# A change to a kernel

A Trainium2 kernel in Tile for eight cores. Each change is traced through the code before it is run; then its result is given, and at the end why.

## The inputs

From the reference program:

~~~python
kernel_name = 'mk_decoder_postln_d1_seqx_r4_f5e23c'
~~~

The reference program's inputs, by name, type and shape, before any split over the cores:

~~~text
x: bfloat16 [2, 1024, 256]
ctx_1024: bfloat16 [2, 77, 256]
mask_Bx1xSxS2_fk0: bfloat16 [2, 1, 1024, 77]
L0_attn_Wq: bfloat16 [256, 256]
L0_attn_bq: bfloat16 [256]
L0_attn_Wk: bfloat16 [256, 256]
L0_attn_bk: bfloat16 [256]
L0_attn_Wv: bfloat16 [256, 256]
L0_attn_bv: bfloat16 [256]
L0_attn_Wp: bfloat16 [256, 256]
L0_attn_bp: bfloat16 [256]
L0_xattn_Wq: bfloat16 [256, 256]
L0_xattn_bq: bfloat16 [256]
L0_xattn_Wk: bfloat16 [256, 256]
L0_xattn_bk: bfloat16 [256]
L0_xattn_Wv: bfloat16 [256, 256]
L0_xattn_bv: bfloat16 [256]
L0_xattn_Wo: bfloat16 [256, 256]
L0_xattn_bo: bfloat16 [256]
L0_ffn_Wg: bfloat16 [256, 8]
L0_ffn_W1: bfloat16 [8, 256, 512]
L0_ffn_b1: bfloat16 [8, 512]
L0_ffn_W2: bfloat16 [8, 512, 256]
L0_ffn_b2: bfloat16 [8, 256]
~~~

## The kernel

This version passes the check below. Lines that stand in the diff are not repeated here, as marked.

~~~python
import math
import concourse.bass as bass
import concourse.tile as tile
from concourse import mybir
from concourse.masks import make_identity
from concourse.kernels.custom_comms.mesh import tile_mesh_allgather_device
BF = mybir.dt.bfloat16
F32 = mybir.dt.float32
ALU = mybir.AluOpType
ACTF = mybir.ActivationFunctionType
AX = mybir.AxisListType
PSUM = bass.MemoryType.PSUM
EPS = 1e-5
def input_shard_spec():
    return {
        "x": ("core_a", None, None),
        "ctx_1024": ("core_a", None, None),
        "mask_Bx1xSxS2_fk0": ("core_a", None, ("core_b", "hbm"), None),
    }
def kernel(tc, ins, outs):
    nc = tc.nc
    x, ctx, msk = ins["x"], ins["ctx_1024"], ins["mask_Bx1xSxS2_fk0"]
    out = outs[0]
    from contextlib import ExitStack
# ... lines 25 to 53 stand in the diff
        ctxs = ctile([77, 256], BF, "ctxs")
        nc.sync.dma_start(out=ctxs[:], in_=ctx[0])
        ms = ctile([128, 2, 77], BF, "ms")
        nc.sync.dma_start(out=ms[:], in_=msk[0, 0].rearrange("(p j) k -> p j k", j=2))
        wg = ctile([128, 2, 8], BF, "wg")
        nc.sync.dma_start(out=wg[:], in_=ins["L0_ffn_Wg"].rearrange("(cb p) e -> p cb e", p=128))
        b2 = ctile([8, 256], BF, "b2")
        nc.sync.dma_start(out=b2[:], in_=ins["L0_ffn_b2"][:, :])
# ... lines 62 to 74 stand in the diff
        nc.gpsimd.affine_select(out=hmask[:], in_=hmask[:], pattern=[[16, 8]], compare_op=ALU.is_ge, fill=0.0, base=15, channel_multiplier=-1)
        hmaskf = ctile([128, 8, 128], BF, "hmaskf")
# ... lines 77 to 327 stand in the diff
~~~

## The check

Each version is built for the chip and then run in the instruction-level simulator with its race detector on. The run must end, and the outputs must be finite and agree with the reference within bounds. A version can fail by a data race, a semaphore race, a deadlock, NaN or inf, wrong values, a read of memory that it has not written, or a refusal by the build. The simulator fills memory that was never written with NaN and refuses most reads of bytes that still belong to an earlier tile. Tile gives a tile its slot at its first write; tiles of one tag take their slots in the order in which the code first writes them, while other ready work may be reordered; a deadlock over slots is found when the kernel is built. The race detector takes semaphore waits and drains, with what follows from them, as order. Queue order serves between TensorE's matmuls and transposes, except in the row-tile case below; on another engine it does not order a compute instruction's write after an earlier compute instruction's read, whatever the distance. It also counts as data races, when nothing orders them, two engines on one PSUM bank and 32-partition quadrant, reads included; two matmuls from different row tiles of one tiling mode into one bank and quadrant; and two Pool instructions in which different Q7 cores both read or both write the same 16 partitions, the cores being counted from each operand's start partition. A wait on an engine's compute instruction covers its earlier compute instructions. Most reads of SBUF or PSUM bytes last written under another tensor's name are refused, padding included.

## Change 1, to the kernel above

~~~diff
--- before.py
+++ after.py
@@ -25,29 +25,48 @@
     with ExitStack() as es:
         cpool = es.enter_context(tc.tile_pool(name="const", bufs=1))
         wpool = es.enter_context(tc.tile_pool(name="work", bufs=2))
-        ppool = es.enter_context(tc.tile_pool(name="pexp", bufs=4))
+        ppool = es.enter_context(tc.tile_pool(name="pexp", bufs=6))
         scps = es.enter_context(tc.tile_pool(name="scps", bufs=2, space=PSUM))
-        mmps = es.enter_context(tc.tile_pool(name="mmps", bufs=2, space=PSUM))
-        yps_pool = es.enter_context(tc.tile_pool(name="yps", bufs=2, space=PSUM))
+        mmps = es.enter_context(tc.tile_pool(name="mmps", bufs=3, space=PSUM))
+        yps_pool = es.enter_context(tc.tile_pool(name="yps", bufs=1, space=PSUM))
         def ctile(shape, dt, name):
             return cpool.tile(shape, dt, name=name, tag=name)
-        pid = nc.sync.partition_id()
-        X = ctile([128, 8, 256], BF, "X")
-        nc.sync.dma_start(out=X[:], in_=x[0].rearrange("(p j) c -> p j c", j=8))
+        def mm_bf(shape, name="tp"):
+            return mmps.tile(shape, BF, name=name, tag="mm")
+        def mm_f(shape, name="mmf"):
+            return mmps.tile(shape, F32, name=name, tag="mm")
+        vcopy = nc.vector.tensor_copy
+        acopy = nc.scalar.copy
+        dummy = ctile([128, 512], BF, "dummy")
+        nc.vector.memset(dummy[:].bitcast(mybir.dt.uint32), 0)
+        for _ in range(2):
+            dps = scps.tile([128, 2, 512], F32, name="sc", tag="sc")
+            for i in range(4):
+                nc.tensor.matmul(dps[:, i % 2, :], lhsT=dummy[:, 0:128], rhs=dummy[:], start=True, stop=True)
         W = {}
         def loadw(eng, key, name):
             W[name] = ctile([128, 2, 256], BF, "W_" + name)
             eng.dma_start(out=W[name][:], in_=ins[key].rearrange("(ob p) c -> p ob c", p=128))
+        xT = ctile([128, 2, 8, 128], BF, "xT")
+        for cb in range(2):
+            nc.sync.dma_start(out=xT[:, cb].rearrange("p a b -> p (a b)"), in_=x[0][:, cb * 128:(cb + 1) * 128], transpose=True)
         loadw(nc.scalar, "L0_attn_Wk", "k")
+        loadw(nc.scalar, "L0_attn_Wq", "q")
+        pid = nc.gpsimd.partition_id()
         xo = ctile([128, 2, 256], BF, "xo")
         base = (pid % 4) * 256
-        nc.sync.dma_start(out=xo[:], in_=x[0, bass.ds(base, 256), :].rearrange("(p j) c -> p j c", j=2))
-        loadw(nc.scalar, "L0_attn_Wq", "q")
-        loadw(nc.sync, "L0_attn_Wv", "v")
+        nc.gpsimd.dma_start(out=xo[:], in_=x[0, bass.ds(base, 256), :].rearrange("(p j) c -> p j c", j=2))
+        ident = ctile([128, 128], BF, "ident")
+        make_identity(nc, ident[:])
+        loadw(nc.scalar, "L0_attn_Wv", "v")
         brow = ctile([44, 128], BF, "brow")
-        for i, k in enumerate(["L0_attn_bq", "L0_attn_bk", "L0_attn_bv", "L0_xattn_bq", "L0_xattn_bk", "L0_xattn_bv"]):
-            nc.gpsimd.dma_start(out=brow[2 * i:2 * i + 2, :], in_=ins[k].rearrange("(r p) -> r p", p=128))
-        nc.gpsimd.dma_start(out=brow[12:44, :], in_=ins["L0_ffn_b1"].rearrange("e (hb p) -> (e hb) p", p=128))
+        def lb(i, k):
+            nc.sync.dma_start(out=brow[2 * i:2 * i + 2, :], in_=ins[k].rearrange("(r p) -> r p", p=128))
+        lb(0, "L0_attn_bq")
+        lb(1, "L0_attn_bk")
+        for i, k in enumerate(["L0_attn_bv", "L0_xattn_bq", "L0_xattn_bk", "L0_xattn_bv"]):
+            lb(2 + i, k)
+        nc.sync.dma_start(out=brow[12:44, :], in_=ins["L0_ffn_b1"].rearrange("e (hb p) -> (e hb) p", p=128))
         loadw(nc.sync, "L0_attn_Wp", "p")
         for n in "qkvo":
             loadw(nc.sync, "L0_xattn_W" + n, "x" + n)
@@ -62,13 +81,11 @@
         bpr = ctile([128, 2, 256], BF, "bpr")
         nc.sync.dma_start(out=bpr[:, 0, :], in_=ins["L0_attn_bp"][:].partition_broadcast(128))
         nc.sync.dma_start(out=bpr[:, 1, :], in_=ins["L0_xattn_bo"][:].partition_broadcast(128))
-        w1 = ctile([128, 8, 2, 512], BF, "w1")
-        w2 = ctile([128, 8, 4, 256], BF, "w2")
+        w1 = [ctile([128, 2, 512], BF, f"w1_{e}") for e in range(8)]
+        w2 = [ctile([128, 4, 256], BF, f"w2_{e}") for e in range(8)]
         for e in range(8):
-            nc.sync.dma_start(out=w1[:, e], in_=ins["L0_ffn_W1"][e].rearrange("(cb p) h -> p cb h", p=128))
-            nc.sync.dma_start(out=w2[:, e], in_=ins["L0_ffn_W2"][e].rearrange("(hb p) d -> p hb d", p=128))
-        ident = ctile([128, 128], BF, "ident")
-        make_identity(nc, ident[:])
+            nc.sync.dma_start(out=w1[e][:], in_=ins["L0_ffn_W1"][e].rearrange("(cb p) h -> p cb h", p=128))
+            nc.sync.dma_start(out=w2[e][:], in_=ins["L0_ffn_W2"][e].rearrange("(hb p) d -> p hb d", p=128))
         hmask = ctile([128, 8], BF, "hmask")
         nc.gpsimd.memset(hmask[:], 1.0)
         nc.gpsimd.affine_select(out=hmask[:], in_=hmask[:], pattern=[[-16, 8]], compare_op=ALU.is_ge, fill=0.0, base=0, channel_multiplier=1)
@@ -77,251 +94,337 @@
         nc.gpsimd.tensor_copy(hmaskf[:], hmask[:].unsqueeze(2).to_broadcast([128, 8, 128]))
         nhalf = ctile([128, 1], F32, "nhalf")
         nc.gpsimd.memset(nhalf[:], -0.5)
-        def mm_bf(shape, name="tp"):
-            return mmps.tile(shape, BF, name=name, tag="mm")
-        def mm_f(shape, name="mmf"):
-            return mmps.tile(shape, F32, name=name, tag="mm")
+        V = [ctile([128, 16, 17], BF, f"V{j}") for j in range(8)]
+        for j in range(8):
+            nc.gpsimd.memset(V[j][:, :, 16:17], 1.0)
         def transpose_blocks(dst, srcs, eng, kp=128):
             ps = mm_bf([128, len(srcs), kp + kp % 2])
             for i, s in enumerate(srcs):
                 nc.tensor.transpose(ps[:, i, :kp], s, ident[:kp, :kp])
             eng(dst, ps[:, :, :kp])
-        vcopy = nc.vector.tensor_copy
-        acopy = nc.scalar.copy
-        sg, alpha, wT = {}, {}, {}
-        def prep_bin(n):
-            sg[n] = ctile([128, 2, 256], BF, "sg_" + n)
-            nc.scalar.activation(sg[n][:], W[n][:], ACTF.Sign)
-            alpha[n] = ctile([128, 2], F32, "alpha_" + n)
-            nc.vector.tensor_reduce(alpha[n][:], W[n][:], op=ALU.add, axis=AX.X, apply_absolute_value=True)
-            sc = {"q": 0.25 / 256.0}.get(n, 1.0 / 256.0)
-            nc.vector.tensor_scalar(alpha[n][:], alpha[n][:], sc, None, ALU.mult)
-            src = sg[n]
-            if n in "vp":
-                src = ctile([128, 2, 256], BF, "sb_" + n)
-                for ob in range(2):
-                    nc.vector.tensor_scalar(src[:, ob], sg[n][:, ob], alpha[n][:, ob:ob + 1], None, ALU.mult)
-            return src
+        def flat(ap):
+            return ap.rearrange("p b o -> p (b o)")
+        asum, wT = {}, {}
         def prep_T(n, src, eng):
             wT[n] = ctile([128, 2, 2, 128], BF, "wT_" + n)
             transpose_blocks(wT[n][:].rearrange("p a b o -> p (a b) o"),
                              [src[:, ob, cb * 128:(cb + 1) * 128] for cb in range(2) for ob in range(2)], eng)
-        bT = ctile([128, 44], F32, "bT")
-        bTps = mm_bf([128, 44])
-        nc.tensor.transpose(bTps[:], brow[:], ident[:44, :44])
-        vcopy(bT[:], bTps[:])
-        bqs = ctile([128, 4], F32, "bqs")
-        nc.vector.tensor_scalar(bqs[:, 0:2], bT[:, 0:2], 0.25, None, ALU.mult)
-        nc.vector.tensor_scalar(bqs[:, 2:4], bT[:, 6:8], 0.25, None, ALU.mult)
-        xT = ctile([128, 2, 8, 128], BF, "xT")
-        for cb in range(2):
-            for jh in range(2):
-                transpose_blocks(xT[:, cb, jh * 4:(jh + 1) * 4, :],
-                                 [X[:, jh * 4 + j, cb * 128:(cb + 1) * 128] for j in range(4)], vcopy)
-        prep_T("k", prep_bin("k"), vcopy)
-        KT = ctile([128, 2, 1024], BF, "KT")
-        for G in range(2):
-            for nh in range(2):
-                ps = mm_f([128, 512])
-                for cb in range(2):
-                    nc.tensor.matmul(ps[:], lhsT=wT["k"][:, cb, G, :], rhs=xT[:, cb, nh * 4:(nh + 1) * 4, :].rearrange("p a b -> p (a b)"),
-                                     start=cb == 0, stop=cb == 1)
-                nc.vector.tensor_scalar(KT[:, G, nh * 512:(nh + 1) * 512], ps[:], alpha["k"][:, G:G + 1], bT[:, 2 + G:3 + G], ALU.mult, ALU.add)
-        prep_T("q", prep_bin("q"), vcopy)
+        def scaled(f):
+            return lambda o, i: nc.vector.tensor_scalar(o, i, f, None, ALU.mult)
+        def sign_of(n):
+            sg = ctile([128, 2, 256], BF, "sg_" + n)
+            nc.scalar.activation(sg[:], W[n][:], ACTF.Sign)
+            return sg
+        def abs_rows(n):
+            asum[n] = ctile([128, 2], F32, "asum_" + n)
+            nc.vector.tensor_reduce(asum[n][:], W[n][:], op=ALU.add, axis=AX.X, apply_absolute_value=True)
+        def scale_rows(n, sg):
+            sb = ctile([128, 2, 256], BF, "sb_" + n)
+            for ob in range(2):
+                nc.vector.tensor_scalar(sb[:, ob], sg[:, ob], asum[n][:, ob:ob + 1], 1.0 / 256.0, ALU.mult, ALU.mult)
+            return sb
+        sgk = sign_of("k")
+        sgq = sign_of("q")
+        prep_T("k", sgk, scaled(1.0 / 256.0))
+        abs_rows("k")
         xoT = ctile([128, 2, 2, 128], BF, "xoT")
         transpose_blocks(xoT[:].rearrange("p a b o -> p (a b) o"),
                          [xo[:, j, cb * 128:(cb + 1) * 128] for cb in range(2) for j in range(2)], vcopy)
-        def q_blocks(qT_in, wname, scale, bias, j, tag):
-            res = []
-            for G in range(2):
-                ps = mm_f([128, 128])
-                for cb in range(2):
-                    nc.tensor.matmul(ps[:], lhsT=wT[wname][:, cb, G, :], rhs=qT_in[cb], start=cb == 0, stop=cb == 1)
-                qt = wpool.tile([128, 128], BF, name="qt", tag="qt")
-                nc.vector.tensor_scalar(qt[:], ps[:], scale[G], bias[G], ALU.mult, ALU.add)
-                qb = wpool.tile([128, 8, 128], BF, name="qblk", tag=f"{tag}{G}")
-                nc.vector.tensor_tensor(qb[:], qt[:].unsqueeze(1).to_broadcast([128, 8, 128]), hmaskf[:], ALU.mult)
-                res.append(qb)
-            return res
-        Qb = [q_blocks([xoT[:, cb, j, :] for cb in range(2)], "q",
-                       [alpha["q"][:, G:G + 1] for G in range(2)], [bqs[:, G:G + 1] for G in range(2)], j, f"qa{j}")
-              for j in range(2)]
-        prep_T("v", prep_bin("v"), vcopy)
-        V = ctile([128, 8, 16, 17], BF, "V")
-        nc.gpsimd.memset(V[:, :, :, 16:17], 1.0)
-        for j in range(8):
-            ps = mm_f([128, 256])
-            for cb in range(2):
-                nc.tensor.matmul(ps[:], lhsT=xT[:, cb, j, :], rhs=wT["v"][:, cb].rearrange("p b o -> p (b o)"), start=cb == 0, stop=cb == 1)
-            vcopy(V[:, j, :, 0:16], ps[:].rearrange("p (h d) -> p h d", d=16))
-        def attention(qblk, kT, v, nkb, kp, yps, em=None, shift=0.0):
+        prep_T("q", sgq, scaled(0.25 / 256.0))
+        abs_rows("q")
+        bT = ctile([128, 44], F32, "bT")
+        bTps = mm_bf([128, 4])
+        nc.tensor.transpose(bTps[:], brow[0:4, :], ident[:4, :4])
+        nc.vector.tensor_scalar(bT[:, 0:2], bTps[:, 0:2], 0.25, None, ALU.mult)
+        vcopy(bT[:, 2:4], bTps[:, 2:4])
+        KT = [[ctile([128, 512], BF, f"KT{G}{nh}") for nh in range(2)] for G in range(2)]
+        def k_proj(G, nh, act):
+            ps = mm_f([128, 512])
+            for cb in range(2):
+                nc.tensor.matmul(ps[:], lhsT=wT["k"][:, cb, G, :], rhs=flat(xT[:, cb, nh * 4:(nh + 1) * 4, :]), start=cb == 0, stop=cb == 1)
+            if act:
+                nc.scalar.activation(KT[G][nh][:], ps[:], ACTF.Identity, scale=asum["k"][:, G:G + 1], bias=bT[:, 2 + G:3 + G])
+            else:
+                nc.vector.tensor_scalar(KT[G][nh][:], ps[:], asum["k"][:, G:G + 1], bT[:, 2 + G:3 + G], ALU.mult, ALU.add)
+        Qb = [[None, None], [None, None]]
+        qts = {}
+        def q_proj(G):
+            ps = mm_f([128, 2, 128])
+            for cb in range(2):
+                nc.tensor.matmul(ps[:].rearrange("p a b -> p (a b)"), lhsT=wT["q"][:, cb, G, :], rhs=flat(xoT[:, cb]), start=cb == 0, stop=cb == 1)
+            qts[G] = ctile([128, 2, 128], BF, f"qt{G}")
+            nc.vector.tensor_scalar(qts[G][:], ps[:], asum["q"][:, G:G + 1], bT[:, G:G + 1], ALU.mult, ALU.add)
+        def q_mask(G, j):
+            Qb[j][G] = ctile([128, 8, 128], BF, f"qblk{j}{G}")
+            nc.vector.tensor_tensor(Qb[j][G][:], qts[G][:, j].unsqueeze(1).to_broadcast([128, 8, 128]), hmaskf[:], ALU.mult)
+        k_proj(0, 0, True)
+        q_proj(0)
+        q_mask(0, 0)
+        k_proj(0, 1, True)
+        def attention(qblk, kT, v, nkb, yps, shift):
             first = True
             for G in range(2):
                 for kb in range(nkb):
                     ps = scps.tile([128, 8, 128], F32, name="sc", tag="sc")
                     for hf in range(2):
-                        nc.tensor.matmul(ps[:kp, hf * 4:(hf + 1) * 4, :], lhsT=kT(G, kb), rhs=qblk[G][:, hf * 4:(hf + 1) * 4, :], start=True, stop=True)
+                        nc.tensor.matmul(ps[:, hf * 4:(hf + 1) * 4, :], lhsT=kT(G, kb), rhs=qblk[G][:, hf * 4:(hf + 1) * 4, :], start=True, stop=True)
                     P = ppool.tile([128, 8, 128], BF, name="P", tag="P")
-                    nc.scalar.activation(P[:kp], ps[:kp], ACTF.Exp, bias=-shift)
-                    if em is not None:
-                        P2 = ppool.tile([128, 8, 128], BF, name="P2", tag="P2", bufs=2)
-                        nc.vector.tensor_tensor(P2[:kp], P[:kp], em.unsqueeze(1).to_broadcast([kp, 8, 128]), ALU.mult)
-                        P = P2
+                    nc.scalar.activation(P[:], ps[:], ACTF.Exp, bias=-shift)
                     for h in range(8):
-                        nc.tensor.matmul(yps[:, G * 8 + h, :], lhsT=P[:kp, h, :], rhs=v(kb, G * 8 + h), start=first, stop=kb == nkb - 1, skip_group_check=True)
+                        nc.tensor.matmul(yps[:, G * 8 + h, :], lhsT=P[:, h, :], rhs=v(kb, G * 8 + h), start=first, stop=kb == nkb - 1, skip_group_check=True)
                         first = False
-        yps = []
-        for j in range(2):
+                    yield
+        def self_attention(j):
             t = yps_pool.tile([128, 16, 17], F32, name="yps", tag="yps")
-            yps.append(t)
-            attention(Qb[j], lambda G, kb: KT[:, G, kb * 128:(kb + 1) * 128], lambda kb, h: V[:, kb, h, :], 8, 128, t, shift=40.0)
-            if j == 0:
-                prep_T("p", prep_bin("p"), vcopy)
-                for n in ("xq", "xk", "xv", "xo"):
-                    prep_T(n, W[n], vcopy)
-                bb = ctile([128, 2, 128, 2], BF, "bb")
-                biasP = ctile([128, 2, 256], F32, "biasP")
-                for i, (bi, wn) in enumerate([(4, "p"), (10, "xo")]):
-                    for cb in range(2):
-                        nc.vector.tensor_copy(bb[:, cb, :, i], bT[:, bi + cb:bi + cb + 1].to_broadcast([128, 128]))
-                    ps = mm_f([128, 256])
-                    for cb in range(2):
-                        nc.tensor.matmul(ps[:], lhsT=bb[:, cb, :, i], rhs=wT[wn][:, cb].rearrange("p b o -> p (b o)"), start=cb == 0, stop=cb == 1)
-                    nc.vector.tensor_tensor(biasP[:, i, :], ps[:], bpr[:, i, :], ALU.add)
-                xr = ctile([128, 2, 256], F32, "xr")
-                for jj in range(2):
-                    nc.gpsimd.tensor_tensor(xr[:, jj], xo[:, jj], biasP[:, 0], ALU.add)
-                cT = ctile([128, 2, 77], BF, "cT")
-                transpose_blocks(cT[:], [ctxs[:, cb * 128:(cb + 1) * 128] for cb in range(2)], vcopy, kp=77)
-                K2 = ctile([128, 2, 77], BF, "K2")
-                for G in range(2):
-                    ps = mm_f([128, 77])
-                    for cb in range(2):
-                        nc.tensor.matmul(ps[:], lhsT=wT["xk"][:, cb, G, :], rhs=cT[:, cb, :], start=cb == 0, stop=cb == 1)
-                    nc.vector.tensor_scalar(K2[:, G], ps[:], bT[:, 8 + G:9 + G], None, ALU.add)
-                V2 = ctile([77, 16, 17], BF, "V2")
-                nc.gpsimd.memset(V2[:, :, 16:17], 1.0)
-                ps = mm_f([77, 256])
+            yps[j] = t
+            yield from attention(Qb[j], lambda G, kb: KT[G][kb // 4][:, (kb % 4) * 128:(kb % 4 + 1) * 128], lambda kb, h: V[kb][:, h, :], 8, t, 40.0)
+            yield
+        yps = [None, None]
+        S = {}
+        def v_proj(j):
+            ps = mm_f([128, 256])
+            for cb in range(2):
+                nc.tensor.matmul(ps[:], lhsT=xT[:, cb, j, :], rhs=flat(wT["v"][:, cb]), start=cb == 0, stop=cb == 1)
+            vcopy(V[j][:, :, 0:16], ps[:].rearrange("p (h d) -> p h d", d=16))
+        def side():
+            abs_rows("v")
+            prep_T("v", scale_rows("v", sign_of("v")), vcopy)
+            for j in range(8):
+                v_proj(j)
+            yield
+            q_proj(1)
+            q_mask(1, 0)
+            k_proj(1, 0, False)
+            yield
+            k_proj(1, 1, False)
+            yield
+            q_mask(0, 1)
+            q_mask(1, 1)
+            yield
+        def side2():
+            ps = mm_bf([128, 44])
+            nc.tensor.transpose(ps[:], brow[:], ident[:44, :44])
+            vcopy(bT[:, 4:44], ps[:, 4:44])
+            abs_rows("p")
+            prep_T("p", scale_rows("p", sign_of("p")), vcopy)
+            yield
+            for n in ("xk", "xv"):
+                prep_T(n, W[n], vcopy)
+            yield
+            cT = ctile([128, 2, 77], BF, "cT")
+            transpose_blocks(cT[:], [ctxs[:, cb * 128:(cb + 1) * 128] for cb in range(2)], vcopy, kp=77)
+            K2 = ctile([128, 2, 77], BF, "K2")
+            K2b = ctile([128, 2, 8, 77], BF, "K2b")
+            for G in range(2):
+                ps = mm_f([128, 77])
                 for cb in range(2):
-                    nc.tensor.matmul(ps[:], lhsT=cT[:, cb, :], rhs=wT["xv"][:, cb].rearrange("p b o -> p (b o)"), start=cb == 0, stop=cb == 1)
-                vcopy(V2[:, :, 0:16], ps[:].rearrange("p (h d) -> p h d", d=16))
-                mmin = ctile([128, 2], F32, "mmin")
-                nc.vector.tensor_reduce(mmin[:], ms[:], op=ALU.min, axis=AX.X)
-                md = ctile([128, 2, 77], F32, "md")
-                emq = ctile([128, 2, 77], BF, "emq")
-                for jj in range(2):
-                    nc.vector.tensor_scalar(md[:, jj], ms[:, jj], mmin[:, jj:jj + 1], None, ALU.subtract)
-                nc.scalar.activation(emq[:], md[:], ACTF.Exp, scale=-1e6)
-                emT = ctile([77, 2, 128], BF, "emT")
-                ps = mm_bf([77, 2, 128])
-                for jj in range(2):
-                    nc.tensor.transpose(ps[:, jj, :], emq[:, jj, :], ident[:])
-                vcopy(emT[:], ps[:])
+                    nc.tensor.matmul(ps[:], lhsT=wT["xk"][:, cb, G, :], rhs=cT[:, cb, :], start=cb == 0, stop=cb == 1)
+                nc.vector.tensor_scalar(K2[:, G], ps[:], bT[:, 8 + G:9 + G], 0.25, ALU.add, ALU.mult)
+                nc.vector.tensor_tensor(K2b[:, G], K2[:, G].unsqueeze(1).to_broadcast([128, 8, 77]), hmaskf[:, :, :77], ALU.mult)
+            S["K2b"] = K2b
+            yield
+            V2 = ctile([77, 16, 17], BF, "V2")
+            nc.gpsimd.memset(V2[:, :, 16:17], 1.0)
+            ps = mm_f([77, 256])
+            for cb in range(2):
+                nc.tensor.matmul(ps[:], lhsT=cT[:, cb, :], rhs=flat(wT["xv"][:, cb]), start=cb == 0, stop=cb == 1)
+            vcopy(V2[:, :, 0:16], ps[:].rearrange("p (h d) -> p h d", d=16))
+            S["V2"] = V2
+            yield
+            for n in ("xq", "xo"):
+                prep_T(n, W[n], vcopy)
+            yield
+            biasP = ctile([128, 2, 256], F32, "biasP")
+            for i, (bi, wn) in enumerate([(4, "p"), (10, "xo")]):
+                bb = ctile([128, 2, 128], BF, f"bb{i}")
+                for cb in range(2):
+                    nc.vector.tensor_copy(bb[:, cb, :], bT[:, bi + cb:bi + cb + 1].to_broadcast([128, 128]))
+                ps = mm_f([128, 256])
+                for cb in range(2):
+                    nc.tensor.matmul(ps[:], lhsT=bb[:, cb, :], rhs=flat(wT[wn][:, cb]), start=cb == 0, stop=cb == 1)
+                nc.vector.tensor_tensor(biasP[:, i, :], ps[:], bpr[:, i, :], ALU.add)
+            xr = ctile([128, 2, 256], F32, "xr")
+            for jj in range(2):
+                nc.gpsimd.tensor_tensor(xr[:, jj], xo[:, jj], biasP[:, 0], ALU.add)
+            S["biasP"], S["xr"] = biasP, xr
+            yield
+            mmin = ctile([128, 2], F32, "mmin")
+            nc.vector.tensor_reduce(mmin[:], ms[:], op=ALU.min, axis=AX.X)
+            md = ctile([128, 2, 77], F32, "md")
+            emq = ctile([128, 2, 77], BF, "emq")
+            for jj in range(2):
+                nc.vector.tensor_scalar(md[:, jj], ms[:, jj], mmin[:, jj:jj + 1], None, ALU.subtract)
+            nc.scalar.activation(emq[:], md[:], ACTF.Exp, scale=-1e6)
+            emT = ctile([77, 2, 128], BF, "emT")
+            ps = mm_bf([77, 2, 128])
+            for jj in range(2):
+                nc.tensor.transpose(ps[:, jj, :], emq[:, jj, :], ident[:])
+            vcopy(emT[:], ps[:])
+            S["emT"] = emT
+            yield
+        def wt(shape, dt, name, **kw):
+            return wpool.tile(shape, dt, name=name, tag=name, **kw)
         def layernorm(z, outs_):
-            st = wpool.tile([128, 6], F32, name="bst", tag="bst")
+            st = wt([128, 6], F32, "bst")
             nc.vector.bn_stats(st[:], z)
-            mv = wpool.tile([128, 2], F32, name="bmv", tag="bmv")
+            mv = wt([128, 2], F32, "bmv")
             nc.vector.bn_aggr(mv[:], st[:])
-            ve = wpool.tile([128, 1], F32, name="bve", tag="bve")
+            ve = wt([128, 1], F32, "bve")
             nc.vector.tensor_scalar(ve[:], mv[:, 1:2], EPS, None, ALU.add)
-            rs = wpool.tile([128, 1], F32, name="brs", tag="brs")
+            rs = wt([128, 1], F32, "brs")
             nc.gpsimd.tensor_tensor(rs[:], ve[:], nhalf[:], ALU.pow)
             for o in outs_:
                 nc.vector.tensor_scalar(o, z, mv[:, 0:1], rs[:], ALU.subtract, ALU.mult)
-        def norm_heads(yp, tag):
-            rd = wpool.tile([128, 16, 1], F32, name="rd", tag="rd")
+        def norm_heads(yp):
+            rd = wt([128, 16, 1], F32, "rd")
             nc.vector.reciprocal(rd[:], yp[:, :, 16:17])
-            yn = wpool.tile([128, 16, 16], BF, name="yn", tag="yn")
+            yn = wt([128, 16, 16], BF, "yn")
             nc.vector.tensor_tensor(yn[:], yp[:, :, 0:16], rd[:].to_broadcast([128, 16, 16]), ALU.mult)
             return yn[:].rearrange("p h d -> p (h d)")
         def toT(src, tag):
-            t = wpool.tile([128, 2, 128], BF, name="tT", tag=tag)
+            t = wt([128, 2, 128], BF, tag)
             transpose_blocks(t[:], [src[:, cb * 128:(cb + 1) * 128] for cb in range(2)], vcopy)
             return t
-        oall = ctile([128, 2, 256], BF, "oall")
-        for j in range(2):
-            yn = norm_heads(yps[j], "a")
+        x2s, x2Ts, gates, accs = [None] * 2, [None] * 2, [None] * 2, [None] * 2
+        def post(j):
+            yn = norm_heads(yps[j])
+            yield
             yT = toT(yn, "yT")
+            yield
             ps = mm_f([128, 256])
             for cb in range(2):
-                nc.tensor.matmul(ps[:], lhsT=yT[:, cb, :], rhs=wT["p"][:, cb].rearrange("p b o -> p (b o)"), start=cb == 0, stop=cb == 1)
-            z = wpool.tile([128, 256], F32, name="z", tag="z")
-            nc.vector.tensor_tensor(z[:], ps[:], xr[:, j], ALU.add)
-            x1 = wpool.tile([128, 256], F32, name="x1", tag="x1")
-            x1b = wpool.tile([128, 256], BF, name="x1b", tag="x1b")
+                nc.tensor.matmul(ps[:], lhsT=yT[:, cb, :], rhs=flat(wT["p"][:, cb]), start=cb == 0, stop=cb == 1)
+            z = wt([128, 256], F32, "z")
+            nc.vector.tensor_tensor(z[:], ps[:], S["xr"][:, j], ALU.add)
+            x1 = wt([128, 256], F32, "x1")
+            x1b = wt([128, 256], BF, "x1b")
             layernorm(z[:], [x1b[:], x1[:]])
+            yield
+            yield
             x1T = toT(x1b, "x1T")
-            xr1 = wpool.tile([128, 256], F32, name="xr1", tag="xr1")
-            nc.gpsimd.tensor_tensor(xr1[:], x1[:], biasP[:, 1], ALU.add)
-            q2 = q_blocks([x1T[:, cb, :] for cb in range(2)], "xq", [0.25, 0.25], [bqs[:, 2 + G:3 + G] for G in range(2)], j, "q2")
-            y2 = yps_pool.tile([128, 16, 17], F32, name="y2", tag="yps")
-            attention(q2, lambda G, kb: K2[:, G], lambda kb, h: V2[:, h, :], 1, 77, y2, em=emT[:, j, :])
-            y2n = norm_heads(y2, "x")
-            y2T = toT(y2n, "y2T")
+            xr1 = wt([128, 256], F32, "xr1")
+            nc.gpsimd.tensor_tensor(xr1[:], x1[:], S["biasP"][:, 1], ALU.add)
+            yield
+            ps = mm_f([128, 2, 128])
+            for G in range(2):
+                for cb in range(2):
+                    nc.tensor.matmul(ps[:, G, :], lhsT=wT["xq"][:, cb, G, :], rhs=x1T[:, cb, :], start=cb == 0 and G == 0, stop=cb == 1, skip_group_check=True)
+            q2 = wt([128, 2, 128], BF, "q2")
+            nc.vector.tensor_tensor(q2[:], ps[:], bT[:, 6:8].unsqueeze(2).to_broadcast([128, 2, 128]), ALU.add)
+            yield
+            y2 = mm_f([128, 16, 17], "y2")
+            first = True
+            for G in range(2):
+                sp = scps.tile([128, 8, 128], F32, name="sc", tag="sc")
+                for h in range(8):
+                    nc.tensor.matmul(sp[:77, h, :], lhsT=S["K2b"][:, G, h, :], rhs=q2[:, G, :], start=h % 4 == 0, stop=True, skip_group_check=True)
+                P = ppool.tile([128, 8, 128], BF, name="P", tag="P")
+                nc.scalar.activation(P[:77], sp[:77], ACTF.Exp)
+                P2 = ppool.tile([128, 8, 128], BF, name="P2", tag="P2", bufs=2)
+                nc.vector.tensor_tensor(P2[:77], P[:77], S["emT"][:, j].unsqueeze(1).to_broadcast([77, 8, 128]), ALU.mult)
+                for h in range(8):
+                    nc.tensor.matmul(y2[:, G * 8 + h, :], lhsT=P2[:77, h, :], rhs=S["V2"][:, G * 8 + h, :], start=first, stop=True, skip_group_check=True)
+                    first = False
+                yield
+            y2n = norm_heads(y2)
+            yield
+            y2T = toT(y2n, "yT")
+            yield
             ps = mm_f([128, 256])
             for cb in range(2):
-                nc.tensor.matmul(ps[:], lhsT=y2T[:, cb, :], rhs=wT["xo"][:, cb].rearrange("p b o -> p (b o)"), start=cb == 0, stop=cb == 1)
-            z2 = wpool.tile([128, 256], F32, name="z2", tag="z2")
+                nc.tensor.matmul(ps[:], lhsT=y2T[:, cb, :], rhs=flat(wT["xo"][:, cb]), start=cb == 0, stop=cb == 1)
+            z2 = wt([128, 256], F32, "z")
             nc.vector.tensor_tensor(z2[:], ps[:], xr1[:], ALU.add)
-            x2 = wpool.tile([128, 256], F32, name="x2", tag="x2")
-            x2b = wpool.tile([128, 256], BF, name="x2b", tag="x2b")
+            x2 = wt([128, 256], F32, "x2")
+            x2b = wt([128, 256], BF, "x2b")
             layernorm(z2[:], [x2b[:], x2[:]])
+            yield
+            yield
             x2T = toT(x2b, "x2T")
+            x2Ts[j] = x2T
+            yield
             lps = mm_f([128, 8])
             for cb in range(2):
                 nc.tensor.matmul(lps[:], lhsT=x2T[:, cb, :], rhs=wg[:, cb, :], start=cb == 0, stop=cb == 1)
-            lg = wpool.tile([128, 8], F32, name="lg", tag="lg")
+            lg = wt([128, 8], F32, "lg")
             vcopy(lg[:], lps[:])
-            mx = wpool.tile([128, 8], F32, name="mx", tag="mx")
+            mx = wt([128, 8], F32, "mx")
             nc.vector.max(out=mx[:], in_=lg[:])
-            nm = wpool.tile([128, 1], F32, name="nm", tag="nm")
+            nm = wt([128, 1], F32, "nm")
             nc.vector.tensor_scalar(nm[:], mx[:, 0:1], -1.0, None, ALU.mult)
-            top2 = wpool.tile([128, 8], F32, name="top2", tag="top2")
-            nc.vector.memset(top2[:, 2:8], 3e38)
+            top2 = wt([128, 8], F32, "top2")
+            nc.gpsimd.memset(top2[:, 2:8], 3e38)
             vcopy(top2[:, 0:2], mx[:, 0:2])
-            rep = wpool.tile([128, 8], F32, name="rep", tag="rep")
+            rep = wt([128, 8], F32, "rep")
             nc.vector.match_replace(out=rep[:], in_to_replace=top2[:], in_values=lg[:], imm_value=-3e38)
-            sel = wpool.tile([128, 8], F32, name="sel", tag="sel")
+            sel = wt([128, 8], F32, "sel")
             nc.vector.tensor_tensor(sel[:], rep[:], lg[:], ALU.not_equal)
-            pe = wpool.tile([128, 8], F32, name="pe", tag="pe")
+            yield
+            pe = wt([128, 8], F32, "pe")
             nc.scalar.activation(pe[:], lg[:], ACTF.Exp, bias=nm[:])
-            sp = wpool.tile([128, 8], F32, name="sp", tag="sp")
-            ssum = wpool.tile([128, 1], F32, name="ssum", tag="ssum")
+            sp = wt([128, 8], F32, "sp")
+            ssum = wt([128, 1], F32, "ssum")
             nc.vector.tensor_tensor(sp[:], pe[:], sel[:], ALU.mult)
             nc.vector.tensor_reduce(ssum[:], sp[:], op=ALU.add, axis=AX.X)
             nc.vector.reciprocal(ssum[:], ssum[:])
-            gate = wpool.tile([128, 8], F32, name="gate", tag="gate")
+            gate = wt([128, 8], F32, "gate")
             nc.vector.tensor_scalar(gate[:], sp[:], ssum[:], None, ALU.mult)
-            gateb = wpool.tile([128, 8], BF, name="gateb", tag="gateb")
+            gateb = wt([128, 8], BF, "gateb")
             vcopy(gateb[:], gate[:])
+            gates[j] = gate
+            yield
             gps = mm_bf([8, 128])
             nc.tensor.transpose(gps[:], gateb[:], ident[:])
-            gT = wpool.tile([8, 128], BF, name="gT", tag="gT")
+            gT = wt([8, 128], BF, "gT")
             vcopy(gT[:], gps[:])
             bps = mm_f([128, 256])
             nc.tensor.matmul(bps[:], lhsT=gT[:], rhs=b2[:], start=True, stop=True)
-            acc = wpool.tile([128, 256], F32, name="acc", tag="acc0")
+            acc = wt([128, 256], F32, f"acc0_{j}")
             nc.vector.tensor_tensor(acc[:], bps[:], x2[:], ALU.add)
+            accs[j] = acc
+            yield
+        def moe(j):
             for e in range(8):
-                hT = wpool.tile([128, 4, 128], BF, name="hT", tag="hT", bufs=3)
-                hps = mm_f([128, 4, 128])
-                for hb in range(4):
-                    for cb in range(2):
-                        nc.tensor.matmul(hps[:, hb, :], lhsT=w1[:, e, cb, hb * 128:(hb + 1) * 128], rhs=x2T[:, cb, :],
-                                         start=(hb == 0 and cb == 0), stop=cb == 1, skip_group_check=True)
-                for hb in range(4):
-                    b = bT[:, 12 + e * 4 + hb:13 + e * 4 + hb]
-                    if hb % 2 == 0:
-                        nc.vector.tensor_scalar(hT[:, hb], hps[:, hb], b, 0.0, ALU.add, ALU.max)
-                    else:
-                        nc.scalar.activation(hT[:, hb], hps[:, hb], ACTF.Relu, bias=b)
+                hps = scps.tile([128, 2, 512], F32, name="sc", tag="sc")
+                for b in range(2):
+                    for i in range(2):
+                        hb = 2 * b + i
+                        for cb in range(2):
+                            nc.tensor.matmul(hps[:, b, i * 128:(i + 1) * 128], lhsT=w1[e][:, cb, hb * 128:(hb + 1) * 128], rhs=x2Ts[j][:, cb, :],
+                                             start=(i == 0 and cb == 0), stop=cb == 1, skip_group_check=True)
+                hT = [wt([128, 2, 128], BF, f"hT{b}", bufs=3) for b in range(2)]
+                for i in range(2):
+                    ba = bT[:, 12 + e * 4 + i:13 + e * 4 + i]
+                    bd = bT[:, 14 + e * 4 + i:15 + e * 4 + i]
+                    nc.scalar.activation(hT[0][:, i], hps[:, 0, i * 128:(i + 1) * 128], ACTF.Relu, bias=ba)
+                    nc.vector.tensor_scalar(hT[1][:, i], hps[:, 1, i * 128:(i + 1) * 128], bd, 0.0, ALU.add, ALU.max)
+                yield
                 yp = mm_f([128, 256])
                 for hb in range(4):
-                    nc.tensor.matmul(yp[:], lhsT=hT[:, hb], rhs=w2[:, e, hb, :], start=hb == 0, stop=hb == 3)
-                nacc = wpool.tile([128, 256], F32, name="acc", tag=f"acc{(e + 1) % 2}")
-                nc.vector.scalar_tensor_tensor(nacc[:], yp[:], gate[:, e:e + 1], acc[:], ALU.mult, ALU.add)
-                acc = nacc
-            layernorm(acc[:], [oall[:, j, :]])
-        every = ctile([128, 8, 512], BF, "every")
-        tile_mesh_allgather_device(tc, every[:], oall[:].rearrange("p a b -> p (a b)"), "R p f -> S p R f", replica_groups=[list(range(8))])
-        nc.sync.dma_start(out=out.rearrange("b t c -> (b t c)").rearrange("(r p f) -> p r f", r=8, p=128), in_=every[:])
+                    nc.tensor.matmul(yp[:], lhsT=hT[hb // 2][:, hb % 2], rhs=w2[e][:, hb, :], start=hb == 0, stop=hb == 3)
+                nacc = wt([128, 256], F32, f"acc{(e + 1) % 2}_{j}")
+                nc.vector.scalar_tensor_tensor(nacc[:], yp[:], gates[j][:, e:e + 1], accs[j][:], ALU.mult, ALU.add)
+                accs[j] = nacc
+                yield
+        def finish(j):
+            o = ctile([128, 256], BF, f"o{j}")
+            layernorm(accs[j][:], [o[:]])
+            ev = ctile([128, 8, 256], BF, f"every{j}")
+            tile_mesh_allgather_device(tc, ev[:], o[:], "R p f -> S p R f", replica_groups=[list(range(8))])
+            dst = out.rearrange("b t c -> (b t c)").rearrange("(r p j f) -> p r j f", r=8, p=128, j=2)
+            nc.sync.dma_start(out=dst[:, :, j, :], in_=ev[:])
+        def run(g):
+            for _ in g:
+                pass
+        def weave(main, other, k=1):
+            for _ in main:
+                for _ in range(k):
+                    next(other, None)
+            run(other)
+        from itertools import chain as ichain
+        weave(self_attention(0), ichain(side(), side2()))
+        weave(self_attention(1), post(0))
+        weave(post(1), moe(0))
+        finish(0)
+        run(moe(1))
+        finish(1)
~~~

### Trace

1. The hunks, in order.
 - Pools: `pexp` 4 to 6 bufs, `mmps` 2 to 3, `yps` 2 to 1. `mm_bf`, `mm_f`, `vcopy`, `acopy` move up. `dummy` plus eight warm-up matmuls use tag `sc`.
 - Loads: `X` and its PE transposes give way to two `transpose=True` DMAs into `xT`. `pid` and `xo` move to the Pool queue. `brow` is loaded by sync DMAs. `ident` moves up.
 - `w1` and `w2` become eight tiles each.
 - `V` becomes eight tiles `V0..V7`, `[128, 16, 17]`, with column 16 memset. `KT` becomes four tiles. `alpha` becomes `asum`, with scales folded into `wT`.
 - `attention`, `self_attention`, `side`, `side2`, `post` and `moe` become generators, run by `weave`.
 - The cross attention masks K (`K2b`) instead of Q. `y2` moves to tag `mm`, and the MoE hidden tile to tag `sc`.
 - The final allgather splits into one per `j`, with a strided `dst`.

2. PSUM space. `sc` is 2·512·4 = 4096 B, two banks, with two bufs: four banks. `mm` is at most 2048 B, with three bufs: three banks. `yps` is 16·17·4 = 1088 B, one bank. The total is 8 of 8 banks, so it fits exactly.

3. Warm-up. `dummy` is zeroed in full through a uint32 view: 512 bf16 are 256 words. Each matmul writes 512 fp32, one bank, and overwrites with `start=True`. Nothing reads `dps`. Two `sc` slots are taken and released, so this is harmless.

4. Transposed load. `x[0][:, cb*128:(cb+1)*128]` is 1024 by 128 bf16, and the destination is 128 partitions by 1024. The dtype is 2 bytes, the destination is SBUF and the queue is sync (HWDGE), as the Trainium skill's DMA page requires. Both transposes are on one queue, so there is one stream. Token order becomes natural: `xT[:, cb, a, b]` is token a·128+b. `KT[G][kb//4]` columns and `V[kb]` rows use the same order, so keys and values pair up.

5. Scales. K: `wT["k"]` holds sign/256, then `asum` multiplies, which matches mean absolute value. Q: 0.25/256 times `asum`, plus `bT[:, 0:2]` already times 0.25. V: sign·`asum`/256 in `scale_rows`. The cross Q bias `bT[:, 6:8]` is unscaled and `K2` takes the 0.25. These agree with the earlier arithmetic.

6. Does `yps` with one buffer deadlock? `self_attention(1)` writes its first PV matmul before the code reaches `norm_heads(yps[0])` in `post(0)`. The readers of `yps[0]` are two DVE instructions that depend only on the finished first attention, not on the second tile. Other ready work may be reordered past the waiting matmuls, so the slot can be released. No cycle is visible here.

7. Now the generator order by hand. The call is `weave(self_attention(0), ichain(side(), side2()))`, and the driver reads:
 `for _ in main:` / `for _ in range(k):` / `next(other, None)`.
 The main generator therefore runs to its first `yield` before `side()` executes any line.

8. What does the first trip of main write? In `attention`, G = 0, kb = 0: two score matmuls read `KT[0][0]` and `Qb[0][0]`. Both were written earlier by `k_proj(0, 0, True)` and `q_mask(0, 0)`. `Exp` fills `P`. Then `for h in range(8)` issues the PV matmuls with `rhs=v(kb, G * 8 + h)`, which is `V[0][:, h, :]`, 17 columns wide. The `yield` sits at the indentation of `for h`, after that loop. The PV matmuls of kb = 0 are thus traced before any of `side()`.

9. Who has written `V[0][:, h, :]` by then? Column 16 comes from `nc.gpsimd.memset(V[j][:, :, 16:17], 1.0)`. Columns 0 to 15 come only from `v_proj`: `vcopy(V[j][:, :, 0:16], ...)`. Every call of `v_proj` is in the first segment of `side()`, as are `wT["v"]` and `abs_rows("v")`. No printed line calls it earlier. The old code filled the whole of `V` before `attention` was called.

10. Could scheduling repair the order? Dependencies follow traced order. The matmul reads `V[0]` first, so the later `vcopy` into the same bytes becomes a write after a read and must wait for the matmul. No schedule can put the copy first. The memset gives the tile its slot, so the build has an address for the partly written tile. `V0` has its own tag in a one-buffer pool, so no earlier tile filled those bytes.

11. Extent. Trip kb = 0 reads 16 unwritten columns for each of eight heads. From kb = 1 on, `side()`'s first segment has filled all eight V tiles. G = 1 is also fine: `Qb[0][1]` and `KT[1][0]` come in the second segment and `KT[1][1]` in the third, before trip 8. Only the first block is affected, but its product opens the accumulation of heads 0 to 7, and unwritten bytes are NaN in the simulator. That would spread through `norm_heads` into the outputs of j = 0.

12. Remaining places. In `weave(self_attention(1), post(0))`, `S["xr"]`, `S["K2b"]`, `S["V2"]` and `S["emT"]` are all set, since the first `weave` ends with `run(other)`. `moe(0)` needs `x2Ts[0]`, `gates[0]` and `accs[0]`, which `post(0)` finishes before the third `weave`. In `post`, the `K2b` matmuls use `start=h % 4 == 0`, one per bank of `sp`, and the columns are disjoint, so the bits work out. In `moe`, ScalarE reads bank 0 and VectorE bank 1, so the two do not share a bank. The collective's body is not printed.

13. Forecast. The fault that holds on every schedule is the PV read of `V[0]` columns 0 to 15 ahead of `v_proj(0)`. It is met early, in the first attention block. It should be reported as a read of memory never written; the same fault could surface as NaN instead.

Verdict before the run: it reads memory that it has not written, or goes out of bounds (chance of passing: 4 in 100).

### Result

The version read memory that it had not written, or went out of bounds.

~~~text
concourse.bass_interp.WorkerFailure: Worker process crashed during simulation: 1 (exit code 1), 2 (exit code 1), 3 (exit code 1), 4 (exit code 1), 5 (exit code 1), 6 (exit code 1), 7 (exit code 1), 8 (exit code 1)
Worker 1 raised RuntimeError: Attempt to read data for sbuf tensor V0_211 (id: 43) accessed memory that's partially uninitialized
(The other workers' errors are in this exception's `raised`, and on stderr.)
~~~

## Trying a fix

Step 9 of the trace found this: `V0_211` is the tile `V0`, partly filled because only the column 16 memset precedes the first PV matmuls. The repair traces `side()`'s first segment, with every `v_proj`, before trip 0; advancing that generator once does so.

~~~diff
--- before.py
+++ after.py
@@ -423,5 +423,7 @@
             run(other)
         from itertools import chain as ichain
-        weave(self_attention(0), ichain(side(), side2()))
+        pre = ichain(side(), side2())
+        next(pre)
+        weave(self_attention(0), pre)
         weave(self_attention(1), post(0))
         weave(post(1), moe(0))
~~~

All eight V tiles are now written before any PV matmul is traced. The second and third segments of `side()` still follow trips 0 and 1, well ahead of trip 8, which needs `Qb[0][1]` and `KT[1][0]`. No tile is added, so space is unchanged. The first segment's `mm` tiles are now traced ahead of trip 0's `sc`, `P` and `yps` tiles, a small deadlock risk. Later code, above all the two allgathers, may hide a fault that the first stop concealed. Chance of passing: 85 in 100.

The patched version passed the check.

The patched version passed, which confirms the cause and the order; it was not run on a chip. The patch cures the fault and keeps the generators and the weaving. It gives up the first block's scores and `Exp` being traced ahead of the V preparation. The whole first segment need not come first: moving only that preparation and `v_proj(0)` ahead of the first `weave`, after their definitions, should do too (not run). The feared slot deadlock and hidden allgather fault did not appear.

## Why change 1 failed

The deciding rule is that the simulator refuses most reads of SBUF bytes before they are written, this matmul's included, and Tile takes dependencies in traced order, so a writer traced later cannot serve an earlier read. Before the change, straight-line code ran all V projections ahead of the first `attention` call. A chip would be harmed as well: the matmul is ordered before the copy, so heads 0 to 7 would accumulate leftover SBUF bytes (not run).

The trace in hindsight. The forecast was right, by the real cause. Steps 7 to 10 decided it. Step 11's count holds: only kb = 0 of G = 0 is affected, and that covers heads 0 to 7. The doubt in step 13 between an unwritten read and NaN is settled by the message. Step 6's single `yps` slot is borne out: the failing version was already built and reached the simulator, and the patched version, which still traces the second tile's first write before `norm_heads(yps[0])`, ran to its end. Step 12 left the collective's body open as not printed; the passing run went through both of its calls.

To carry over. When straight-line code becomes interleaved generators, trace which generator runs to its first `yield` first, and check that all the bytes read there are written by a line already executed; a tile that is written only in part is no fault in itself.
